# Moving the window one-hot scratch and the float iota used by the edge-chunk builders from SBUF into spare PSUM columns

A Trainium2 kernel in raw Bass, reviewed for correctness before it was run.

## The reference

~~~python
import numpy as np
import jax
import jax.numpy as jnp
def _softmax(x, axis=-1):
    return jax.nn.softmax(x, axis=axis)
def _gelu(x):
    return jax.nn.gelu(x, approximate=True)
def _silu(x):
    return jax.nn.silu(x)
def _sigmoid(x):
    return jax.nn.sigmoid(x)
def _layernorm(x, axis=-1, eps=1e-05):
    m = jnp.mean(x, axis=axis, keepdims=True)
    v = jnp.var(x, axis=axis, keepdims=True)
    return (x - m) / jnp.sqrt(v + eps)
def _scatter_add(tgt, idx, src, axis=0):
    return tgt.at[idx].add(src)
def _segment_sum(src, seg, n):
    return jax.ops.segment_sum(src, seg, n)
kernel_name = 'mk_gnn_resnorm_d2_gnn_r32_2d070c'
def setup_inputs(seed: int=0):
    np.random.seed(seed)
    _w = jnp.asarray
    def _rec_inputs():
        import jax
        import jax.numpy as jnp
        _gk = jax.random.key(seed)
        x = -0.0005121 + 1.001 * jax.random.normal(jax.random.fold_in(_gk, 1), (3125, 64), jnp.float32)
        _s = jax.random.randint(jax.random.fold_in(_gk, 2), (25000,), 0, 3125, jnp.int32)
        _d = jax.random.randint(jax.random.fold_in(_gk, 3), (25000,), 0, 3125, jnp.int32)
        _loop = jnp.arange(3125, dtype=jnp.int32)
        src = jnp.concatenate([_s, _d, _loop])
        dst = jnp.concatenate([_d, _s, _loop])
        _o = jnp.argsort(dst, stable=True)
        src = src[_o]
        dst = dst[_o]
        edge_attr_3 = jax.random.uniform(jax.random.fold_in(_gk, 12), (53125, 3), jnp.float32, 0.0, 0.999999)
        edge_attr_64 = -8.16379e-05 + 0.999858 * jax.random.normal(jax.random.fold_in(_gk, 13), (53125, 64), jnp.float32)
        return (x, src, dst, edge_attr_3, edge_attr_64)
    x, src, dst, edge_attr_3, edge_attr_64 = _rec_inputs()
    def _L0_gnn_setup():
        import jax, jax.numpy as jnp
        import numpy as np
        N, E = (50000, 25000)
        C_IN, C_OUT, DIM, K = (64, 64, 3, 2)
        EPS = 1e-05
        def _spline_basis(edge_attr):
            D = edge_attr.shape[1]
            v = edge_attr * (K - 1)
            k0 = jnp.floor(v)
            frac = v - k0
            k0 = k0.astype(jnp.int32)
            bits = np.stack(np.unravel_index(np.arange(2 ** D), (2,) * D), axis=-1).astype(np.int32)
            bits_f = jnp.asarray(bits, dtype=edge_attr.dtype)
            w = jnp.where(bits_f[None] > 0, frac[:, None, :], 1.0 - frac[:, None, :])
            weights = jnp.prod(w, axis=-1)
            idx_d = jnp.clip(k0[:, None, :] + bits[None], 0, K - 1)
            radix = jnp.asarray(K ** np.arange(D), dtype=jnp.int32)
            idx = jnp.sum(idx_d * radix, axis=-1)
            return (weights, idx)
        key = jax.random.key(seed)
        k1, k2, k3, k4, k5 = jax.random.split(key, 5)
        x = jax.random.normal(k1, (N, C_IN), dtype=jnp.float32)
        edge_index = jax.random.randint(k2, (2, E), 0, N, dtype=jnp.int32)
        edge_attr = jax.random.uniform(k3, (E, DIM), dtype=jnp.float32)
        W = jax.random.normal(k4, (K ** DIM, C_IN, C_OUT), dtype=jnp.float32) * 0.05
        root = jax.random.normal(k5, (C_IN, C_OUT), dtype=jnp.float32) * 0.05
        gamma = jnp.ones((C_OUT,), dtype=jnp.float32)
        beta = jnp.zeros((C_OUT,), dtype=jnp.float32)
        return {'x': x, 'edge_attr': edge_attr, 'W': W, 'root': root, 'gamma': gamma, 'beta': beta, 'edge_index': edge_index}
    _L0_gnn_all = _L0_gnn_setup()
    _L0_gnn_in = {k: v for k, v in _L0_gnn_all.items() if k in ('W', 'root', 'gamma', 'beta')}
    del _L0_gnn_all
    def _L1_gnn_setup():
        import jax, jax.numpy as jnp
        import numpy as np
        N_NODES = 3125
        N_EDGES = 50000
        EMB = 64
        BN_EPS = 1e-05
        key = jax.random.key(seed)
        ks = jax.random.split(key, 8)
        node_feats = jax.random.normal(ks[0], (N_NODES, EMB), dtype=jnp.float32)
        edge_feats = jax.random.normal(ks[1], (N_EDGES, EMB), dtype=jnp.float32)
        src = jax.random.randint(ks[2], (N_EDGES,), 0, N_NODES, dtype=jnp.int32)
        dst = jax.random.randint(ks[3], (N_EDGES,), 0, N_NODES, dtype=jnp.int32)
        lim1 = 1.0 / np.sqrt(EMB)
        lim2 = 1.0 / np.sqrt(2 * EMB)
        W1 = jax.random.uniform(ks[4], (EMB, 2 * EMB), minval=-lim1, maxval=lim1, dtype=jnp.float32)
        b1 = jax.random.uniform(ks[5], (2 * EMB,), minval=-lim1, maxval=lim1, dtype=jnp.float32)
        W2 = jax.random.uniform(ks[6], (2 * EMB, EMB), minval=-lim2, maxval=lim2, dtype=jnp.float32)
        b2 = jax.random.uniform(ks[7], (EMB,), minval=-lim2, maxval=lim2, dtype=jnp.float32)
        bn_gamma = jnp.ones((EMB,), dtype=jnp.float32)
        bn_beta = jnp.zeros((EMB,), dtype=jnp.float32)
        return {'node_feats': node_feats, 'edge_feats': edge_feats, 'src': src, 'dst': dst, 'W1': W1, 'b1': b1, 'W2': W2, 'b2': b2, 'bn_gamma': bn_gamma, 'bn_beta': bn_beta}
    _L1_gnn_all = _L1_gnn_setup()
    _L1_gnn_in = {k: v for k, v in _L1_gnn_all.items() if k in ('W1', 'b1', 'W2', 'b2', 'bn_gamma', 'bn_beta')}
    del _L1_gnn_all
    return {'x': x, 'src': src, 'dst': dst, 'edge_attr_3': edge_attr_3, 'edge_attr_64': edge_attr_64, 'L0_gnn_W': _L0_gnn_in['W'], 'L0_gnn_root': _L0_gnn_in['root'], 'L0_gnn_gamma': _L0_gnn_in['gamma'], 'L0_gnn_beta': _L0_gnn_in['beta'], 'L1_gnn_W1': _L1_gnn_in['W1'], 'L1_gnn_b1': _L1_gnn_in['b1'], 'L1_gnn_W2': _L1_gnn_in['W2'], 'L1_gnn_b2': _L1_gnn_in['b2'], 'L1_gnn_bn_gamma': _L1_gnn_in['bn_gamma'], 'L1_gnn_bn_beta': _L1_gnn_in['bn_beta']}
def reference(x, src, dst, edge_attr_3, edge_attr_64, L0_gnn_W, L0_gnn_root, L0_gnn_gamma, L0_gnn_beta, L1_gnn_W1, L1_gnn_b1, L1_gnn_W2, L1_gnn_b2, L1_gnn_bn_gamma, L1_gnn_bn_beta):
    import jax
    import jax.numpy as jnp
    def _L0_gnn_ref(x, edge_attr, W, root, gamma, beta, edge_index):
        import jax, jax.numpy as jnp
        import numpy as np
        N, E = (50000, 25000)
        C_IN, C_OUT, DIM, K = (64, 64, 3, 2)
        EPS = 1e-05
        def _spline_basis(edge_attr):
            D = edge_attr.shape[1]
            v = edge_attr * (K - 1)
            k0 = jnp.floor(v)
            frac = v - k0
            k0 = k0.astype(jnp.int32)
            bits = np.stack(np.unravel_index(np.arange(2 ** D), (2,) * D), axis=-1).astype(np.int32)
            bits_f = jnp.asarray(bits, dtype=edge_attr.dtype)
            w = jnp.where(bits_f[None] > 0, frac[:, None, :], 1.0 - frac[:, None, :])
            weights = jnp.prod(w, axis=-1)
            idx_d = jnp.clip(k0[:, None, :] + bits[None], 0, K - 1)
            radix = jnp.asarray(K ** np.arange(D), dtype=jnp.int32)
            idx = jnp.sum(idx_d * radix, axis=-1)
            return (weights, idx)
        src, dst = (edge_index[0], edge_index[1])
        Etot = edge_attr.shape[0]
        S = W.shape[0]
        weights, idx = _spline_basis(edge_attr)
        B = jnp.zeros((Etot, S), dtype=x.dtype).at[jnp.arange(Etot)[:, None], idx].add(weights)
        xj = x[src]
        z = (B[:, :, None] * xj[:, None, :]).reshape(Etot, S * x.shape[1])
        msg = z @ W.reshape(S * x.shape[1], W.shape[2])
        agg = jax.ops.segment_sum(msg, dst, num_segments=x.shape[0])
        cnt = jax.ops.segment_sum(jnp.ones((Etot,), dtype=x.dtype), dst, num_segments=x.shape[0])
        out = agg / jnp.maximum(cnt, 1.0)[:, None] + x @ root
        mean = jnp.mean(out, axis=0)
        var = jnp.var(out, axis=0)
        y = (out - mean) * jax.lax.rsqrt(var + EPS) * gamma + beta
        return jax.nn.elu(y)
    def _L1_gnn_ref(node_feats, edge_feats, src, dst, W1, b1, W2, b2, bn_gamma, bn_beta):
        import jax, jax.numpy as jnp
        import numpy as np
        N_NODES = 3125
        N_EDGES = 50000
        EMB = 64
        BN_EPS = 1e-05
        n_nodes = node_feats.shape[0]
        msg = node_feats[src] + edge_feats
        agg = jax.ops.segment_sum(msg, dst, num_segments=n_nodes)
        h = jax.nn.relu(agg @ W1 + b1) @ W2 + b2
        mean = jnp.mean(h, axis=0)
        var = jnp.mean(jnp.square(h - mean), axis=0)
        h = (h - mean) * jax.lax.rsqrt(var + BN_EPS) * bn_gamma + bn_beta
        return h
    edge_index = jnp.stack([src, dst])
    x = _layernorm(x + _L0_gnn_ref(x, edge_attr_3, L0_gnn_W, L0_gnn_root, L0_gnn_gamma, L0_gnn_beta, edge_index), axis=-1)
    x = _layernorm(x + _L1_gnn_ref(x, edge_attr_64, src, dst, L1_gnn_W1, L1_gnn_b1, L1_gnn_W2, L1_gnn_b2, L1_gnn_bn_gamma, L1_gnn_bn_beta), axis=-1)
    return x
_drawn_inputs = setup_inputs
def setup_inputs(seed=0):
    import zlib
    import numpy as np
    out = dict(_drawn_inputs(seed))
    spreads = {'L0_gnn_gamma': (1.0, 0.2),
     'L0_gnn_beta': (0.0, 0.1),
     'L1_gnn_bn_gamma': (1.0, 0.2),
     'L1_gnn_bn_beta': (0.0, 0.1)}
    factors = {'L1_gnn_b1': 3.927, 'L1_gnn_b2': 8.0}
    for name, (base, spread) in spreads.items():
        noise = np.random.default_rng([zlib.crc32(name.encode()), seed]).standard_normal(out[name].shape)
        drawn = base * np.exp(spread * noise) if base else spread * noise
        out[name] = jnp.asarray(drawn.astype(out[name].dtype))
    for name, factor in factors.items():
        out[name] = (out[name] * factor).astype(out[name].dtype)
    return out
~~~

## The kernel before

This version passed the check below.

Parts that the change does not touch are left out, as marked.

~~~python
from contextlib import ExitStack
import concourse.bass as bass
from concourse import mybir
F32 = mybir.dt.float32
I32 = mybir.dt.int32
I16 = mybir.dt.int16
U8 = mybir.dt.uint8
F8 = mybir.dt.float8e4
BF16 = mybir.dt.bfloat16
ALU = mybir.AluOpType
ACT = mybir.ActivationFunctionType
AX = mybir.AxisListType
def gnn_two_layers(nc, x, src, dst, ea3, ea64, wk_d, root_d, gamma0, beta0,
                   w1_d, b1_d, w2_d, b2_d, gamma1, beta1, out):
    P = 128
    N, C = x.shape
    E = src.shape[0]
    NK = wk_d.shape[0]
    HID = w1_d.shape[1]
    D = ea3.shape[1]
    SLOTS = 4
    CH = 8
    T = -(-E // (P * CH * SLOTS)) * CH * SLOTS
    NCH = T // CH
    AHEAD = SLOTS
    STEP = 2
    IDXS = STEP * CH
    GATHERED = CH * 16
    LEAD_TRIPS = 4
    WIN = 12
    KIN = NK + 1
    ZW = KIN * WIN
    RW = CH * WIN
    NR = -(-(N + WIN) // RW)
    NPAD = NR * RW
    PN = 125
    NT = N // PN
    TPB = 7
    NB = -(-NT // TPB)
    NQ = -(-NT // 4)
    FULL = E // P
    REST = E - FULL * P
    BLK = -(-T // P)
    LASTROWS = FULL - (BLK - 1) * P
    TB = T - (BLK - 1) * P
    GROUP = 2
    GWIN = 20
    PAIRS = NT * GWIN
    G = T // GROUP
    GPC = CH // GROUP
    NA = -(-(N + GWIN) // 4) * 4
    MB = 4
    AB = 4 * PN
    NAB = -(-N // AB)
    SPLIT = 3
    HIGH_BITS = -0x0F0F0F10
    COUNT_SCALE = 512.0
    NOWHERE = -8192.0
    MAGIC = 12582912.0
    EPS = 1e-5
    assert N == PN * NT and NB <= 4 and BLK == 4 and D == 3 and NK == 8 and NAB == 7
    assert 0 <= LASTROWS < TB and P == 2 * C and HID == P and FULL == T - 1 and GPC == MB
    ctx = ExitStack()
    with ctx:
        def sb(name, shape, dt=F32):
            return ctx.enter_context(nc.sbuf_tensor(name, shape, dt))
        def sem(name):
            return ctx.enter_context(nc.semaphore(name))
        adj = sb("adj", [P, NT, NA], U8)
        src_col = sb("src_col", [P, T + AHEAD * CH], I32)
        idx = sb("idx", [P, AHEAD * CH], I32)
        dst_col = sb("dst_col", [P, T])
        rel = sb("rel", [P, T + STEP * CH])
        comb = sb("comb", [P, T + STEP * CH])
        srcp = sb("srcp", [P, T + STEP * CH])
        missed_row = sb("missed_row", [P, 1])
        missed_any = sb("missed_any", [1, 2], I32)
        base_f = sb("base_f", [1, T + 1])
        base = sb("base", [1, T], I32)
        turn = sb("turn", [1, G], I32)
        basis = sb("basis", [P, T + STEP * CH, KIN])
        place = adj[:, :, :].rearrange("p t w -> p (t w)").bitcast(F32)
        sizes = [BLK * P * D, BLK * P, BLK * P, D * T * 2, T * 4, T, T, T, T, T, T,
                 BLK * P, BLK * P, N]
        ends = [sum(sizes[:n + 1]) for n in range(len(sizes))]
        lead = NT * NA // 4 - ends[-1]
        (ea3_rows, src_rows_f, dst_rows_f, w_lohi, w_pair, real, missed, missed2, srcf, srcj, steps_bad,
         src_rows, dst_rows, xt) = (
            place[:, lead + e - n:lead + e] for n, e in zip(sizes, ends))
        ea3_rows = ea3_rows.rearrange("p (b e d) -> p b e d", b=BLK, e=P)
        src_rows_f = src_rows_f.rearrange("p (b e) -> p b e", b=BLK)
        dst_rows_f = dst_rows_f.rearrange("p (b e) -> p b e", b=BLK)
        src_rows = src_rows.bitcast(I32).rearrange("p (b e) -> p b e", b=BLK)
        dst_rows = dst_rows.bitcast(I32).rearrange("p (b e) -> p b e", b=BLK)
        w_lohi = w_lohi.rearrange("p (d t s) -> p d t s", d=D, s=2)
        w_pair = w_pair.rearrange("p (t s) -> p t s", s=4)
        whot = sb("whot", [P, 2, CH, ZW])
        ohp = sb("ohp", [P, 2, CH, PN], BF16)
        pair = sb("pair", [P, 2, CH, PAIRS], BF16)
        rows = sb("rows", [P, SLOTS, CH, P])
        z_sb = sb("z_sb", [P, 2, CH, KIN, WIN])
        agg = sb("agg", [P, 2, NPAD])
        x_nm = sb("x_nm", [PN, NT, C])
        u = sb("u", [P, N])
        xt = xt[0:C, :]
        hid = rows[:, :, :, :].rearrange("p s t c -> p (s t c)")[:, 0:N]
        xroot = u[0:PN, 0:NT * C].rearrange("p (t c) -> p t c", c=C)
        ident = sb("ident", [P, P])
        ones = sb("ones", [P, P])
        iota_i = pair[:, 0, 0:2, :].rearrange("p t w -> p (t w)").bitcast(I32)
        iota_h = sb("iota_h", [P, PAIRS], I16)
        iota_f = sb("iota_f", [P, PN])
        hot = sb("hot", [P, CH, WIN])
        wk = sb("wk", [C, NK, C])
        root = sb("root", [C, C])
        w1 = sb("w1", [P, HID])
        w2 = sb("w2", [HID, C])
        b1 = sb("b1", [HID, 1])
        vecs = sb("vecs", [PN, 5, C])
        h = pair[0:PN, :, :, :].rearrange("p s t w -> p (s t w)").bitcast(F32)[:, 0:NT * C].rearrange(
            "p (t c) -> p t c", c=C)
        sq = whot[0:PN, :, :, :].rearrange("p s t w -> p (s t w)")[:, 0:NT * C].rearrange("p (t c) -> p t c", c=C)
        x1 = z_sb[0:PN, :, :, :, :].rearrange("p b t k w -> p (b t k w)")[:, 0:NT * C].rearrange(
            "p (t c) -> p t c", c=C)
        res = xroot
        bank_sums = pair[0:PN, :, :, :].rearrange("p s t w -> p (s t w)").bitcast(F32)[
            :, NT * C:NT * C + 2 * NB * C].rearrange("p (n b c) -> p n b c", n=2, b=NB)
        inv_cnt = sb("inv_cnt", [PN, NT])
        mean = sb("mean", [PN, C])
        var = sb("var", [PN, C])
        std = sb("std", [PN, C])
        scale = sb("scale", [PN, C])
        ln_sum = sb("ln_sum", [PN, NT])
        ln_mean = sb("ln_mean", [PN, NT])
        ln_var = sb("ln_var", [PN, NT])
        ln_std = sb("ln_std", [PN, NT])
        ln_rstd = sb("ln_rstd", [PN, NT])
        over = h.rearrange("p t c -> p (t c)").bitcast(I32)[:, 0:NA // 4]
        over_f = sq.rearrange("p t c -> p (t c)")[:, 0:NA // 4]
        over_row = sb("over_row", [PN, 1])
        fb_idx = sb("fb_idx", [P, 1], I32)
        fb_rel = sb("fb_rel", [P, 2])
        fb_hot = sb("fb_hot", [P, RW])
        fb_whot = rows[:, 1, :, :].rearrange("p t c -> p (t c)")[:, 0:CH * ZW].rearrange(
            "p (t k w) -> p t k w", k=KIN, w=WIN)
        table = basis[0:PN, :, :].rearrange("p t k -> p (t k)").bitcast(BF16)[:, 0:NT * SPLIT * C].rearrange(
            "p (t c) -> p t c", c=SPLIT * C)
        x1_dram = nc.dram_tensor("x1_scratch", (N, C), F32).ap()
        ps = ctx.enter_context(nc.psum_tensor("ps", [P, 8, 512], F32))
        z_ps, t_ps, m_ps = ps[:, 0:2, :], ps[:, 2:4, :], ps[:, 4:4 + MB, :]
        pads_set = sem("pads_set")
        src_loaded, dst_loaded, ea3_loaded = sem("src_loaded"), sem("dst_loaded"), sem("ea3_loaded")
        x_loaded, weights_loaded, vecs_loaded = sem("x_loaded"), sem("weights_loaded"), sem("vecs_loaded")
        pool_step = sem("pool_step")
        ident_ready, iota_ready, ones_ready = sem("ident_ready"), sem("iota_ready"), sem("ones_ready")
        src_f_ready, dst_f_ready = sem("src_f_ready"), sem("dst_f_ready")
        src_turned, dst_turned, ea3_turned = sem("src_turned"), sem("dst_turned"), sem("ea3_turned")
        src_col_ready, dst_col_ready, basis_in = sem("src_col_ready"), sem("dst_col_ready"), sem("basis_in")
        base_ready = sem("base_ready")
        base_spread, missed_ready, missed_summed, flag_ready = (
            sem("base_spread"), sem("missed_ready"), sem("missed_summed"), sem("flag_ready"))
        over_ready, over_summed, over_flag_ready = sem("over_ready"), sem("over_summed"), sem("over_flag_ready")
        xt_turned, xt_ready, xroot_done, xroot_ready = (
            sem("xt_turned"), sem("xt_ready"), sem("xroot_done"), sem("xroot_ready"))
        idx_ready = sem("idx_ready")
        begun = sem("begun")
        gathered = [sem(f"gathered{s}") for s in range(SLOTS)]
        ea_loaded = [sem(f"ea_loaded{s}") for s in range(SLOTS)]
        ea_rest_loaded = sem("ea_rest_loaded")
        hot_ready, whot_ready, oh_ready = sem("hot_ready"), sem("whot_ready"), sem("oh_ready")
        whot_used = sem("whot_used")
        z_done, zsb_ready = sem("z_done"), sem("zsb_ready")
        t_ready, added = sem("t_ready"), sem("added")
        m_ready = sem("m_ready")
        agg_done, adj_kept = sem("agg_done"), sem("adj_kept")
        fb_ea, fb_z, fb_zsb, fb_done = sem("fb_ea"), sem("fb_z"), sem("fb_zsb"), sem("fb_done")
        fb_fetched = [sem("fb0_fetched"), sem("fb1_fetched")]
        fb_idx_ready = [sem("fb0_idx_ready"), sem("fb1_idx_ready")]
        fb_w, fb_t = [sem("fb0_w"), sem("fb1_w")], [sem("fb0_t"), sem("fb1_t")]
        fb_step, fb_added = [sem("fb0_step"), sem("fb1_step")], [sem("fb0_added"), sem("fb1_added")]
        turned0, counts_turned = sem("turned0"), sem("counts_turned")
        counts_read, half_kept, halves_added = sem("counts_read"), sem("half_kept"), sem("halves_added")
        h_ready = [sem("h0_ready"), sem("h1_ready")]
        h_summed = [sem("h0_summed"), sem("h1_summed")]
        sq_summed = [sem("sq0_summed"), sem("sq1_summed")]
        sums_ready = [sem("sums0_ready"), sem("sums1_ready")]
        centred = [sem("centred0"), sem("centred1")]
        squared = [sem("squared0"), sem("squared1")]
        vars_ready = [sem("vars0_ready"), sem("vars1_ready")]
        var_ready = [sem("var0_ready"), sem("var1_ready")]
        std_ready = [sem("std0_ready"), sem("std1_ready")]
        y_ready, exp_ready = sem("y_ready"), sem("exp_ready")
        ln_centred = [sem("ln_centred0"), sem("ln_centred1")]
        ln_squared = [sem("ln_squared0"), sem("ln_squared1")]
        ln_var_ready = [sem("ln_var0_ready"), sem("ln_var1_ready")]
        ln_std_ready = [sem("ln_std0_ready"), sem("ln_std1_ready")]
        x1_ready, x1_stored, out_ready, out_stored = (
            sem("x1_ready"), sem("x1_stored"), sem("out_ready"), sem("out_stored"))
        table_ready, adj_summed = sem("table_ready"), sem("adj_summed")
        u_act_ready, u_dve_ready = sem("u_act_ready"), sem("u_dve_ready")
        hid_ps_ready, hid_ready, h1_ps_ready = sem("hid_ps_ready"), sem("hid_ready"), sem("h1_ps_ready")
        dve_step = sem("dve_step")
        block = ctx.enter_context(nc.Block())
        def upper_halves(a):
            lead = [slice(None)] * (len(a.shape) - 1)
            return a.bitcast(BF16)[(*lead, slice(1, None, 2))]
        def node_major(a):
            return a.rearrange("(t p) c -> p t c", p=PN)
        def quad_tiles(b):
            return range(4 * b, min(4 * b + 4, NT))
        def halves_of(b):
            ts = quad_tiles(b)
            bank, at = (b, 0) if b < NQ - 1 else (7, P)
            return ps[0:PN, bank, at:at + len(ts) * P].rearrange("p (t a c) -> p t a c", a=2, c=C)
        def bank_tiles(b):
            return range(b * TPB, min((b + 1) * TPB, NT))
        ea64_full = ea64[0:FULL * P, :].rearrange("(t p) c -> p t c", p=P)
        adj8 = adj[:, :, :].bitcast(F8)
        @block.sync
        def _(sp):
            sp.wait_ge(pads_set, 3)
            def load_rows(tile, d, loaded, per):
                lead = (BLK - 1) * P * P
                view = d if per == 1 else d.rearrange("e d -> (e d)")
                sp.dma_start(tile[:, 0:BLK - 1], view[0:lead * per].rearrange(
                    "(b r k) -> r b k", b=BLK - 1, r=P)).then_inc(loaded, 16)
                sp.dma_start(tile[0:LASTROWS, BLK - 1], view[lead * per:FULL * P * per].rearrange(
                    "(r k) -> r k", r=LASTROWS)).then_inc(loaded, 16)
                sp.dma_start(tile[LASTROWS:LASTROWS + 1, BLK - 1, 0:REST * per],
                             view[FULL * P * per:E * per].rearrange("(r k) -> r k", r=1)).then_inc(loaded, 16)
            load_rows(src_rows, src, src_loaded, 1)
            load_rows(dst_rows, dst, dst_loaded, 1)
            load_rows(ea3_rows[:, :, :, :].rearrange("p b e d -> p b (e d)"), ea3, ea3_loaded, D)
            sp.dma_start(x_nm[:, :, :], node_major(x)).then_inc(x_loaded, 16)
            sp.dma_start(root[:, :], root_d).then_inc(weights_loaded, 16)
# ... lines 236 to 240 left out
            for n, v in enumerate((gamma0, beta0, b2_d, gamma1, beta1)):
                sp.dma_start(vecs[:, n, :], v.rearrange("(a c) -> a c", a=1).to_broadcast([PN, C])
                             ).then_inc(vecs_loaded, 16)
            def load_ea(c, s):
# ... lines 245 to 316 left out
        def _(pe):
# ... lines 318 to 340 left out
            for g in range(-(-NT // 4)):
                if g >= 2:
                    pe.wait_ge(xt_ready, g - 1)
                for j in range(4 * g, min(4 * g + 4, NT)):
                    last = nc.tensor.transpose(t_ps[0:C, g % 2, (j % 4) * PN:(j % 4 + 1) * PN],
                                               x_nm[:, j, :], ident[0:PN, 0:PN])
                last.then_inc(xt_turned, 1)
# ... lines 348 to 357 left out
            def count_pairs(c, g, n, par=0):
                t = g * GROUP + n
                if n == 0:
                    if t % (CH // 2) == 0:
                        pe.wait_ge(oh_ready, c * 2 + (t // (CH // 2) + 1))
                    pe.wait_ge(adj_kept, c * GPC + (g + 1))
                return nc.tensor.matmul(m_ps[0:PN, g, 0:PAIRS], ohp[:, par, t, :], pair[:, par, t, :],
                                        start=(n == 0), stop=(n == GROUP - 1), skip_group_check=True)
            def carry_over(c, g, par):
# ... lines 367 to 373 left out
            def sum_ea(par, z_of):
                nc.tensor.matmul(t_ps[C:P, par, RW:2 * RW], ident[:, C:P], z_of[:, :, NK, :],
                                 start=True, stop=True)
            def through_kernels(par, z_of, ready):
                for k in range(NK):
                    low = C * (k % 2)
                    last = nc.tensor.matmul(t_ps[low:low + C, par, 0:RW], wk[:, k, :], z_of[0:C, :, k, :],
                                            start=(k < 2), stop=(k >= NK - 2))
                last.then_inc(ready, 1)
            def count_edges(par, hot_of):
                return nc.tensor.matmul(t_ps[0:C, par, RW:2 * RW], upper_halves(ones[:, 0:C]),
                                        upper_halves(hot_of)[:, :, NK * WIN:ZW], start=True, stop=True)
            pe.wait_ge(t_ready, 2)
            count_pairs(0, 0, 0)
            count_pairs(0, 0, 1).then_inc(m_ready, 1)
            count_pairs(0, 1, 0)
            count_pairs(0, 1, 1)
            def chunk(i, s, first=False):
# ... lines 392 to 396 left out
                for t in range(CH):
# ... lines 398 to 412 left out
                    if t == CH // 2 - 1 and not first:
                        pe.wait_ge(zsb_ready, c * 2 + 2)
                        sum_ea(prev, z_sb[:, prev, :, :, :])
                        through_kernels(prev, z_sb[:, prev, :, :, :], t_ready)
                pe.wait_ge(added, c * CH + CH)
                count_edges(par, whot[:, par, :, :]).then_inc(whot_used, 1)
# ... lines 419 to 424 left out
            sum_ea(1, z_sb[:, 1, :, :, :])
            through_kernels(1, z_sb[:, 1, :, :, :], t_ready)
            flag = pe.value_load(missed_any[0:1, 0:1], min_val=0, max_val=1 << 30)
            with pe.If(flag > 0):
# ... lines 429 to 465 left out
            def adj_part(b, j):
                return adj8[0:PN, j, b * AB:min((b + 1) * AB, N)]
            def sum_part(b, low):
                return ps[low:low + C, b, 0:min(AB, N - b * AB)]
            for tb in range(NB):
                pe.wait_ge(table_ready, tb + 1)
# ... lines 472 to 486 left out
            with pe.If(flag1 > 0):
                with pe.Fori(0, T) as t:
                    with pe.Fori(0, NR) as r:
                        n = t * NR + r
                        pe.wait_ge(fb_fetched[1], t * 16 + 16)
                        pe.wait_ge(fb_w[1], n + 1)
                        nc.tensor.matmul(ps[C:P, 7, 0:RW], rows[:, 0, 0, 0:C], fb_hot[:, :],
                                         start=True, stop=True).then_inc(fb_t[1], 1)
            def hid_bank(b):
                return (7, 0)[b % 2]
            for b in range(NAB):
                n = min(AB, N - b * AB)
# ... lines 499 to 512 left out
        def _(act):
# ... lines 514 to 519 left out
            for g in range(-(-NT // 4)):
                act.wait_ge(xt_turned, g + 1)
                n = min(4, NT - 4 * g) * PN
                nc.scalar.copy(xt[:, 4 * g * PN:4 * g * PN + n], t_ps[0:C, g % 2, 0:n]).then_inc(xt_ready, 1)
            act.wait_ge(xroot_done, 1)
            for b in range(NB):
# ... lines 526 to 537 left out
            def keep_z(c, par, half):
                if half == 0:
                    act.wait_ge(t_ready, c + 1)
                act.wait_ge(z_done, c * 2 + (2 * SLOTS + half + 1))
                n = CH // 2
# ... lines 543 to 625 left out
        def _(dve):
# ... lines 627 to 630 left out
                dve.wait_ge(dve_step, steps[0])
            nc.vector.memset(src_rows[0:TB, BLK - 1, :], 0).then_inc(pads_set, 1)
            nc.vector.memset(dst_rows[0:TB, BLK - 1, :], int(NOWHERE)).then_inc(pads_set, 1)
            nc.vector.memset(ea3_rows[0:TB, BLK - 1, :, :], 0.0).then_inc(pads_set, 1)
            nc.vector.memset(ones[:, :], 1.0).then_inc(ones_ready, 1)
            nc.vector.memset(base_f[0:1, T:T + 1], float(N))
            nc.vector.memset(fb_rel[:, :], 0.0).then_inc(z_done, 2 * SLOTS)
            nc.vector.memset(agg[:, :, :], 0.0)
            dve.wait_ge(src_loaded, 48)
            nc.vector.tensor_copy(src_rows_f[:, 0:BLK - 1, :], src_rows[:, 0:BLK - 1, :])
            nc.vector.tensor_copy(src_rows_f[0:TB, BLK - 1, :], src_rows[0:TB, BLK - 1, :]).then_inc(src_f_ready, 1)
            dve.wait_ge(dst_loaded, 48)
            nc.vector.tensor_copy(dst_rows_f[:, 0:BLK - 1, :], dst_rows[:, 0:BLK - 1, :])
            nc.vector.tensor_copy(dst_rows_f[0:TB, BLK - 1, :], dst_rows[0:TB, BLK - 1, :]).then_inc(dst_f_ready, 1)
            dve.wait_ge(src_turned, 1)
            nc.vector.tensor_copy(src_col[:, T:T + AHEAD * CH], ps[:, 4, 0:AHEAD * CH])
            nc.vector.tensor_copy(srcf[:, :], ps[:, 4, 0:T])
            nc.vector.tensor_copy(src_col[:, 0:T], ps[:, 4, 0:T]).then_inc(src_col_ready, 1)
            dve.wait_ge(dst_turned, 1)
            nc.vector.tensor_copy(base_f[0:1, 0:T], ps[0:1, 5, 0:T]).then_inc(base_ready, 1)
            nc.vector.tensor_copy(base[0:1, 0:T], ps[0:1, 5, 0:T])
            nc.vector.tensor_copy(dst_col[:, :], ps[:, 5, 0:T]).then_inc(dst_col_ready, 1)
            nc.vector.memset(basis[:, :, NK], 1.0)
            nc.vector.memset(basis[:, T:T + STEP * CH, 0:NK], 0.0)
            nc.vector.memset(comb[:, T:T + STEP * CH], -1.0)
            nc.vector.memset(srcp[:, T:T + STEP * CH], 0.0)
            nc.vector.memset(rel[:, T:T + STEP * CH], -1.0)
            dve.wait_ge(src_col_ready, 1)
            then_wait(nc.vector.tensor_scalar(srcj[:, :], srcf[:, :], 1.0 / PN, -0.496, ALU.mult, ALU.add))
            then_wait(nc.vector.tensor_scalar(srcj[:, :], srcj[:, :], MAGIC, -MAGIC, ALU.add, ALU.add))
            nc.vector.scalar_tensor_tensor(out=srcp[:, 0:T], in0=srcj[:, :], scalar=-float(PN), in1=srcf[:, :],
                                           op0=ALU.mult, op1=ALU.add)
            dve.wait_ge(base_ready, 1)
            dve.wait_ge(dst_col_ready, 1)
            dve.wait_ge(base_spread, 1)
            then_wait(nc.vector.tensor_tensor(rel[:, 0:T], dst_col[:, :], ps[:, 6, 0:T], ALU.subtract))
            group_rel = missed2.rearrange("p (g n) -> p g n", n=GROUP)
            then_wait(nc.vector.tensor_tensor(
                group_rel, dst_col[:, :].rearrange("p (g n) -> p g n", n=GROUP),
                ps[:, 6, 0:T].rearrange("p (g n) -> p g n", n=GROUP)[:, :, 0:1].to_broadcast([P, G, GROUP]),
                ALU.subtract))
            then_wait(nc.vector.scalar_tensor_tensor(out=comb[:, 0:T], in0=srcj[:, :], scalar=float(GWIN),
                                                     in1=missed2[:, :], op0=ALU.mult, op1=ALU.add))
            then_wait(nc.vector.tensor_scalar(real[:, :], dst_col[:, :], 0.0, None, ALU.is_ge))
            nc.vector.scalar_tensor_tensor(out=missed[:, :], in0=rel[:, 0:T], scalar=0.0, in1=real[:, :],
                                           op0=ALU.is_lt, op1=ALU.mult)
            nc.vector.tensor_tensor(missed2[:, :], dst_col[:, :], ps[:, 4, 0:T], ALU.is_gt)
            group_step = steps_bad[0:1, 0:G]
            then_wait(nc.vector.tensor_tensor(group_step, base_f[0:1, GROUP:T + 1:GROUP], base_f[0:1, 0:T:GROUP],
                                              ALU.subtract))
            then_wait(nc.vector.tensor_scalar(turn[0:1, :], group_step, 0.0, float(GWIN - 1), ALU.max, ALU.min))
            then_wait(nc.vector.tensor_scalar(group_step, group_step, float(GWIN - 1), None, ALU.is_gt))
            then_wait(nc.vector.tensor_tensor(missed[0:1, 0:G], missed[0:1, 0:G], group_step, ALU.add))
            then_wait(nc.vector.tensor_tensor(srcf[0:1, :], base_f[0:1, 1:T + 1], base_f[0:1, 0:T], ALU.subtract))
            then_wait(nc.vector.tensor_tensor(missed[:, :], missed[:, :], missed2[:, :], ALU.add))
            nc.vector.tensor_scalar(steps_bad[0:1, :], srcf[0:1, :], 1.0, None, ALU.is_lt)
            then_wait(nc.vector.tensor_scalar(srcf[0:1, :], srcf[0:1, :], float(WIN - 1), None, ALU.is_gt))
            then_wait(nc.vector.tensor_tensor(missed[0:1, :], missed[0:1, :], steps_bad[0:1, :], ALU.add))
            then_wait(nc.vector.tensor_tensor(missed[0:1, :], missed[0:1, :], srcf[0:1, :], ALU.add))
            then_wait(nc.vector.tensor_tensor(missed[0:1, 0:1], missed[0:1, 0:1], base_f[0:1, 0:1], ALU.add))
            nc.vector.reduce_sum(missed_row[:, :], missed[:, :], axis=AX.X).then_inc(missed_ready, 1)
            dve.wait_ge(missed_summed, 1)
            nc.vector.tensor_copy(missed_any[0:1, 0:1], ps[0:1, 5, 0:1]).then_inc(flag_ready, 1)
            for d in range(D):
                dve.wait_ge(ea3_turned, d + 1)
                last = nc.vector.tensor_scalar(w_lohi[:, d, :, 1], ps[:, (0, 1, 7)[d], 0:T], 0.0, 1.0,
                                               ALU.max, ALU.min)
            last.then_inc(basis_in, 1)
            dve.wait_ge(basis_in, 1)
            then_wait(nc.vector.tensor_scalar(w_lohi[:, :, :, 0], w_lohi[:, :, :, 1], -1.0, 1.0, ALU.mult, ALU.add))
            for hi in range(2):
                last = nc.vector.tensor_tensor(w_pair[:, :, 2 * hi:2 * hi + 2], w_lohi[:, 0, :, :],
                                               w_lohi[:, 1, :, hi:hi + 1].to_broadcast([P, T, 2]), ALU.mult)
            then_wait(last)
            for hi in range(2):
                last = nc.vector.tensor_tensor(basis[:, 0:T, 4 * hi:4 * hi + 4], w_pair[:, :, :],
                                               w_lohi[:, 2, :, hi:hi + 1].to_broadcast([P, T, 4]), ALU.mult)
            then_wait(last)
            dve.wait_ge(iota_ready, 1)
            nc.vector.tensor_copy(iota_f[:, :], iota_i[:, 0:PN])
            then_wait(nc.vector.tensor_copy(iota_h[:, :], iota_i[:, 0:PAIRS]))
            def each(v, n):
                return v.rearrange("p (t a) -> p t a", a=1).to_broadcast([P, v.shape[-1], n])
            def iota_to(n, tiles):
                return iota_f[:, 0:n].rearrange("p (a w) -> p a w", a=1).to_broadcast([P, tiles, n])
            def build_weights(c, par):
                dve.wait_ge(whot_ready, c)
                nc.vector.tensor_tensor(hot[:, :, :], iota_to(WIN, CH), each(rel[:, bass.ds(c * CH, CH)], WIN), ALU.is_equal
                                        ).then_inc(hot_ready, 1)
                dve.wait_ge(whot_used, c)
                dve.wait_ge(hot_ready, c + 1)
                nc.vector.tensor_tensor(
                    whot[:, par, :, :].rearrange("p t (k w) -> p t k w", k=KIN),
                    hot[:, :, :].rearrange("p t (a w) -> p t a w", a=1).to_broadcast([P, CH, KIN, WIN]),
                    basis[:, bass.ds(c * CH, CH), :].rearrange("p t (k a) -> p t k a", a=1
                                                               ).to_broadcast([P, CH, KIN, WIN]),
                    ALU.mult).then_inc(whot_ready, 1)
            def build_pairs(c, par, half):
                n = CH // 2
                for t in range(half * n, (half + 1) * n):
                    nc.vector.tensor_scalar(pair[:, par, t, :], iota_h[:, :], comb[:, bass.ds(c * CH + t, 1)], None,
                                            ALU.is_equal)
                nc.vector.tensor_tensor(ohp[:, par, half * n:(half + 1) * n, :], iota_to(PN, n),
                                        each(srcp[:, bass.ds(c * CH + half * n, n)], PN), ALU.is_equal
                                        ).then_inc(oh_ready, 1)
            def starts_of(c, ts):
                return [dve.value_load(bass.AP(base, offset=c * CH + t, ap=[[T, 1], [1, 1]])) for t in ts]
            def add_windows(c, par, at):
                dve.wait_ge(t_ready, c + 3)
                for t in range(CH):
                    view = bass.AP(agg, offset=at[t], ap=[[2 * NPAD, P], [NPAD, 2], [1, WIN]])
                    dve.wait_ge(added, c * CH + (t + 2 * CH))
                    nc.vector.tensor_tensor(
                        view, view, t_ps[:, par, 0:2 * RW].rearrange("p (a w) -> p a w", a=2)[:, :, t * WIN:(t + 1) * WIN],
                        ALU.add).then_inc(added, 1)
            nc.vector.memset(fb_hot[:, :], 0.0).then_inc(added, 2 * CH)
            dve.wait_ge(xroot_ready, 1)
            nc.vector.memset(adj[0:PN, :, N:NA], 0).then_inc(adj_kept, MB)
            nc.vector.memset(fb_rel[:, :], 0.0).then_inc(zsb_ready, 2)
            nc.vector.memset(over_row[:, :], 0.0).then_inc(whot_used, 1)
            nc.vector.memset(t_ps, 0.0).then_inc(t_ready, 2)
            for c in range(STEP):
                for half in range(2):
                    build_pairs(c, c, half)
                build_weights(c, c)
            def two_chunks(i, first=False):
                for par in range(STEP):
                    c, after, before = i * STEP + par, i * STEP + (par + STEP), i * STEP + (par - 1)
                    adds = not (first and par == 0)
                    dve.wait_ge(m_ready, c * GPC + (GPC // 2 + 1))
                    if adds:
                        at = starts_of(before, range(CH // 2))
                    build_pairs(after, par, 0)
                    if adds:
                        at += starts_of(before, range(CH // 2, CH))
                        add_windows(before, 1 - par, at)
                    dve.wait_ge(m_ready, c * GPC + (GPC + 1))
                    build_pairs(after, par, 1)
                    build_weights(after, par)
            two_chunks(0, first=True)
            with nc.Fori(1, NCH // STEP, engines=[dve.engine], head_slot={dve.engine: 0}) as i:
                two_chunks(i)
            add_windows(NCH - 1, 1, starts_of(NCH - 1, range(CH)))
            dve.wait_ge(added, T + 2 * CH)
            dve.sem_inc(agg_done, 1)
            def all_ranges(t, layer, into, of):
                nc.vector.tensor_copy(fb_rel[:, 0:1], dst_col[:, bass.ds(t, 1)]).then_inc(fb_step[layer], 1)
                with dve.Fori(0, NR) as r:
                    n = t * NR + r
                    dve.wait_ge(fb_step[layer], n + t + 1)
                    one_hot = nc.vector.tensor_scalar(fb_hot[:, :], iota_f[:, 0:RW], fb_rel[:, 0:1], None, ALU.is_equal)
                    one_hot.then_inc(fb_step[layer], 1)
                    dve.wait_ge(fb_step[layer], n + t + 2)
                    if layer == 0:
                        for w in range(CH):
                            last = nc.vector.tensor_tensor(
                                fb_whot[:, w, :, :],
                                fb_hot[:, w * WIN:(w + 1) * WIN].rearrange("p (a n) -> p a n", a=1
                                                                           ).to_broadcast([P, KIN, WIN]),
                                basis[:, bass.ds(t, 1), :].rearrange("p a k -> p k a").to_broadcast([P, KIN, WIN]),
                                ALU.mult)
                        last.then_inc(fb_w[0], 1)
                    else:
                        dve.sem_inc(fb_w[1], 1)
                    nc.vector.tensor_scalar(fb_rel[:, 0:1], fb_rel[:, 0:1], float(-RW), None, ALU.add)
                    dve.wait_ge(fb_t[layer], n + 1)
                    view = into(r)
                    nc.vector.tensor_tensor(view, view, of, ALU.add).then_inc(fb_added[layer], 1)
                    dve.wait_ge(fb_added[layer], n + 2)
            flag = dve.value_load(missed_any[0:1, 0:1], min_val=0, max_val=1 << 30)
            with dve.If(flag > 0):
                dve.wait_ge(agg_done, 1)
                nc.vector.memset(agg[:, :, :], 0.0).then_inc(fb_added[0], 1)
                dve.wait_ge(fb_added[0], 1)
                with dve.Fori(0, T) as t:
                    all_ranges(t, 0, lambda r: agg[:, :, bass.ds(r * RW, RW)],
                               t_ps[:, 0, 0:2 * RW].rearrange("p (a w) -> p a w", a=2))
            dve.sem_inc(agg_done, 1)
            def tiles_of(a, b):
                ts = bank_tiles(b)
                return a[:, ts[0]:ts[-1] + 1, :]
            def spread(v, b):
                return v.rearrange("p (a c) -> p a c", a=1).to_broadcast([PN, len(bank_tiles(b)), C])
            def per_node(v, b):
                ts = bank_tiles(b)
                return v[:, ts[0]:ts[-1] + 1].rearrange("p (t a) -> p t a", a=1).to_broadcast([PN, len(ts), C])
            def sum_tiles(of, n, b, done):
                nc.vector.tensor_reduce(bank_sums[:, n, b, :], tiles_of(of, b).rearrange("p t c -> p c t"),
                                        AX.X, ALU.add).then_inc(done, 1)
            def batch_norm(layer, gamma, beta):
                dve.wait_ge(sums_ready[layer], 1)
                then_wait(nc.vector.tensor_scalar(mean[:, :], ps[0:PN, 6, 0:C], 1.0 / N, None, ALU.mult))
                for b in range(NB):
                    nc.vector.tensor_tensor(tiles_of(h, b), tiles_of(h, b), spread(mean[:, :], b),
                                            ALU.subtract).then_inc(centred[layer], 1)
                for b in range(NB):
                    dve.wait_ge(squared[layer], b + 1)
                    sum_tiles(sq, 1, b, sq_summed[layer])
                dve.wait_ge(vars_ready[layer], 1)
                nc.vector.tensor_scalar(var[:, :], ps[0:PN, 7, 0:C], 1.0 / N, EPS, ALU.mult, ALU.add
                                        ).then_inc(var_ready[layer], 1)
                dve.wait_ge(std_ready[layer], 1)
                then_wait(nc.vector.reciprocal(std[:, :], std[:, :]))
                then_wait(nc.vector.tensor_tensor(scale[:, :], std[:, :], gamma, ALU.mult))
                for b in range(NB):
# ... lines 836 to 920 left out
            with dve.If(flag1 > 0):
# ... lines 922 to 924 left out
                with dve.Fori(0, T) as t:
                    all_ranges(t, 1, lambda r: agg[C:P, 1, bass.ds(r * RW, RW)], ps[C:P, 7, 0:RW])
                dve.sem_inc(fb_done, 1)
            for b in range(NAB):
# ... lines 929 to 946 left out
_INS = ["x", "src", "dst", "edge_attr_3", "edge_attr_64", "L0_gnn_W", "L0_gnn_root", "L0_gnn_gamma",
        "L0_gnn_beta", "L1_gnn_W1", "L1_gnn_b1", "L1_gnn_W2", "L1_gnn_b2", "L1_gnn_bn_gamma", "L1_gnn_bn_beta"]
def kernel(**inputs):
# ... lines 950 to 954 left out
    for name in _INS:
        a = np.ascontiguousarray(inputs[name])
        arrays[f"in_{name}"] = a
        args.append(nc.dram_tensor(f"in_{name}", a.shape, mybir.dt.from_np(a.dtype), kind="ExternalInput").ap())
    out = nc.dram_tensor("out", inputs["x"].shape, F32, kind="ExternalOutput").ap()
    gnn_two_layers(nc, *args, out)
    got = run_bass_kernel_spmd(nc, [arrays], core_ids=[0])
    return got.results[0]["out"]
~~~

## The change

The Vector engine's one-hot builders for each edge chunk read two SBUF tensors, so they compete with GpSimd for the shared SBUF read interface. The change places the scratch `hot` and a copy of the iota, `iota_p`, in columns of PSUM banks 2 and 3 that the kernel-product tiles `t_ps` leave free. Each builder then has one PSUM input and one SBUF input, and the SBUF tensor `hot` is freed. The initial clear of `t_ps` is narrowed to the columns in use, and the iota is copied in once before the chunk loop.

~~~diff
--- before.py
+++ after.py
@@ -109,9 +109,8 @@
         ones = sb("ones", [P, P])
         iota_i = pair[:, 0, 0:2, :].rearrange("p t w -> p (t w)").bitcast(I32)
         iota_h = sb("iota_h", [P, PAIRS], I16)
         iota_f = sb("iota_f", [P, PN])
-        hot = sb("hot", [P, CH, WIN])
         wk = sb("wk", [C, NK, C])
         root = sb("root", [C, C])
         w1 = sb("w1", [P, HID])
         w2 = sb("w2", [HID, C])
@@ -147,8 +146,10 @@
             "p (t c) -> p t c", c=SPLIT * C)
         x1_dram = nc.dram_tensor("x1_scratch", (N, C), F32).ap()
         ps = ctx.enter_context(nc.psum_tensor("ps", [P, 8, 512], F32))
         z_ps, t_ps, m_ps = ps[:, 0:2, :], ps[:, 2:4, :], ps[:, 4:4 + MB, :]
+        hot = ps[:, 2, 320:320 + CH * WIN].rearrange("p (t w) -> p t w", w=WIN)
+        iota_p = ps[:, 3, 320:320 + PN]
         pads_set = sem("pads_set")
         src_loaded, dst_loaded, ea3_loaded = sem("src_loaded"), sem("dst_loaded"), sem("ea3_loaded")
         x_loaded, weights_loaded, vecs_loaded = sem("x_loaded"), sem("weights_loaded"), sem("vecs_loaded")
         pool_step = sem("pool_step")
@@ -711,9 +712,9 @@
             then_wait(nc.vector.tensor_copy(iota_h[:, :], iota_i[:, 0:PAIRS]))
             def each(v, n):
                 return v.rearrange("p (t a) -> p t a", a=1).to_broadcast([P, v.shape[-1], n])
             def iota_to(n, tiles):
-                return iota_f[:, 0:n].rearrange("p (a w) -> p a w", a=1).to_broadcast([P, tiles, n])
+                return iota_p[:, 0:n].rearrange("p (a w) -> p a w", a=1).to_broadcast([P, tiles, n])
             def build_weights(c, par):
                 dve.wait_ge(whot_ready, c)
                 nc.vector.tensor_tensor(hot[:, :, :], iota_to(WIN, CH), each(rel[:, bass.ds(c * CH, CH)], WIN), ALU.is_equal
                                         ).then_inc(hot_ready, 1)
@@ -747,9 +748,10 @@
             dve.wait_ge(xroot_ready, 1)
             nc.vector.memset(adj[0:PN, :, N:NA], 0).then_inc(adj_kept, MB)
             nc.vector.memset(fb_rel[:, :], 0.0).then_inc(zsb_ready, 2)
             nc.vector.memset(over_row[:, :], 0.0).then_inc(whot_used, 1)
-            nc.vector.memset(t_ps, 0.0).then_inc(t_ready, 2)
+            nc.vector.memset(t_ps[:, :, 0:2 * RW], 0.0).then_inc(t_ready, 2)
+            then_wait(nc.vector.tensor_copy(iota_p, iota_f[:, :]))
             for c in range(STEP):
                 for half in range(2):
                     build_pairs(c, c, half)
                 build_weights(c, c)
~~~

## The check

The check is the build for the chip, then a run in the instruction-level simulator with its race detector on. The run must end, and the outputs must be finite and agree with the reference within bounds. The ways it can end:

A. it passes
B. a data race: two accesses to the same memory (SBUF, PSUM or DRAM) that nothing orders, a PSUM bank conflict among them
C. a semaphore race: a wait that different increments can meet, or an increment or clear that is not ordered with a wait and can change what the wait sees
D. deadlock or hang: instructions wait on each other for ever, whether the build finds the cycle, the simulator stops, or the run times out
E. NaN or inf turns up in an output or on the way
F. wrong values: finite, but they differ from the reference by more than the check allows
G. a read of memory that was never written or still holds another tile's data, or an access out of bounds
H. the build refuses the kernel: no space, an operand or instruction that the hardware rules do not allow, or a check of the builder such as low-precision accumulation
I. the chip stops the program with an error

## The review, before the run

**Column layout.** `RW = CH * WIN = 96`, so PE results in `t_ps` occupy columns 0:192 of banks 2 and 3. `hot` takes bank 2, columns 320:416, and `iota_p` takes bank 3, columns 320:445. Both fit in 512 fp32 columns, and no bytes overlap in the main loop. The earlier x transposes use columns up to 500, but `dve.wait_ge(xroot_ready, 1)` precedes the new writes. Safe by address.

**Operand rules.** Each changed `tensor_tensor` has one PSUM input: `iota_p` with `rel` or `srcp`, and `hot` with `basis`. The only PSUM outputs are fp32. Slices, broadcasts and rearranges keep their former shapes. Safe.

**Initialisation and same-engine order.** `iota_p` is written under `then_wait` before any builder runs. `hot` is fully written before each read, ordered by `dve.wait_ge(hot_ready, c + 1)`. Its rewrite waits on `dve.wait_ge(whot_ready, c)`. Safe.

**Written bits.** A `start=True` matmul clears bits over the bank, not data. The old kernel already relied on this: `through_kernels` starts groups after `count_edges` filled columns 96:192. `hot` and `iota_p` keep their values.

**Semaphore counts.** `t_ready` still starts at 2 and `whot_used` at 1. The extra `then_wait` is counted outside the loops. No count changes.

**Bank sharing.** This is the weak area. The Trainium skill's "PSUM — Partial Sum Buffer" page says a TensorE write and a VectorE access to the same bank and quadrant collide even at disjoint columns. They must be ordered by bank, not by address.

The old code satisfied this. `add_windows` reads a bank only after `t_ready`, and PE writes it again only after `pe.wait_ge(added, c * CH + CH)`. For chunk c+1 that wait is 8c+16, exactly the total after `add_windows(c-1)`. The new accesses have no such pairing.

1. `build_pairs(after, par, 0)` reads `iota_p` in bank 3 on every chunk, gated only by `m_ready >= 4c+3`. In chunk c, PE runs `sum_ea(prev, ...)` and `through_kernels(prev, ...)` at `t == CH // 2 - 1`. For even c, `prev` is 1, so nine matmuls write bank 3, across all four quadrants. DVE waits for `t_ready` only later, inside `add_windows`. PE waits on `zsb_ready`, which ACT raises. Nothing visible orders this 500-element read against those writes.

2. `build_pairs(after, par, 1)` reads bank 3 after `m_ready >= 4c+5`. For odd c, `count_edges(c)` writes `t_ps[0:C, 1, RW:2 * RW]`, also bank 3, at the end of the same chunk. Its `added` wait is satisfied by windows added two chunks earlier, so it does not wait for this read.

3. `build_weights(after, par)` writes `hot` in bank 2 before it reaches `dve.wait_ge(whot_used, c)`. For even c, `count_edges(c)` writes bank 2 and is what raises `whot_used`. The wait therefore protects `whot` but comes too late for `hot`.

4. After that wait, the multiply reads `hot` in bank 2 over 8 × 9 × 12 = 864 elements. PE moves on to chunk c+1, whose mid-chunk `through_kernels` writes bank 2 when c is even. Its weights for c+1 were built a chunk earlier, so no visible wait ties it to this multiply.

The loop runs 52 chunks in 26 double trips, so each pattern recurs many times. The builders are meant to overlap PE, so real overlap is likely. Some PE chunk lines are left out, but the diff adds no wait on PE.

**Numerics.** Comparisons and products use the same fp32 values. If the bank overlap goes unreported, the values should match.

**Fallback.** The flagged branches still use the SBUF `iota_f`. Unaffected.

The least trusted place is `iota_to` reading bank 3 from `build_pairs`, closely followed by the `hot` write in bank 2. The remaining route to a pass is a race detector that compares bytes only.

Chances: A 14%, B 76%, C 1%, D 1%, E 1%, F 3%, G 1%, H 2%, I 1%.

Forecast: B

## The result

The version failed with a data race.

~~~text
PsumBankConflict: PSUM bank conflict (core 0): PE WRITE(ps) and the earlier DVE WRITE(ps) both use PSUM bank 2, partitions 0-31, and nothing orders them: the earlier instruction is DVE instruction #83 and engine PE is only synchronized with DVE instructions through #77. Two engines may not access one 2048-byte PSUM bank within the same 32-partition quadrant at the same time, reads included and whether or not their bytes overlap (here partitions 0-127 on DVE and 0-63 on PE): the bank is one single-ported RAM per partition and the hardware does not arbitrate. On trn2 the NEFF runs to completion and NRT reports TRAINIUM_NC_ERROR_TYPE_PSUM_COLLISION (NRT_EXEC_COMPLETED_WITH_ERR, code 1004), a colliding read can return corrupted data and a colliding Activation or DVE write is mostly dropped; measured for every pairing of a PE write, an Activation read or write and a DVE read or write in one block, clean across quadrants and across banks. Order the two with a semaphore wait, or put them on different banks. (neuron-cc's scheduler fences such pairs, in a pass concourse does not run; Tile serializes the accesses to each PSUM bank.)
Prior Instruction I-2645 : DVE TensorTensor wait:S[whot_ready]>=1 out=[dt.float32@ps_set+1344:[[4096, 128], [1, 96]]] in=[dt.float32@ps_set+1856:[[4096, 128], [0, 8], [1, 12]], dt.float32@rel_set+8:[[432, 128], [1, 8], [0, 12]]] op=AluOpType.is_equal  update:S[hot_ready]++1
Current Instruction I-741 :  PE Matmult wait:S[added]>=8 out=[dt.float32@ps_set+1120:[[4096, 64], [1, 96]]] in=[dt.bfloat16@whot_set+193:[[3456, 128], [216, 8], [2, 12]], dt.bfloat16@ones_set+1:[[256, 128], [2, 64]]] start_tensor_calc=True stop_tensor_calc=True tile_size=(128, 64) tile_position=(0, 0)  update:S[whot_used]++1
~~~

## The repair

A later version passed the same check. Against the failing version:

~~~diff
--- before.py
+++ after.py
@@ -104,18 +104,19 @@
         u = sb("u", [P, N])
         xt = xt[0:C, :]
         hid = rows[:, :, :, :].rearrange("p s t c -> p (s t c)")[:, 0:N]
         xroot = u[0:PN, 0:NT * C].rearrange("p (t c) -> p t c", c=C)
         ident = sb("ident", [P, P])
         ones = sb("ones", [P, P])
         iota_i = pair[:, 0, 0:2, :].rearrange("p t w -> p (t w)").bitcast(I32)
         iota_h = sb("iota_h", [P, PAIRS], I16)
         iota_f = sb("iota_f", [P, PN])
+        hot = sb("hot", [P, CH, WIN])
         wk = sb("wk", [C, NK, C])
         root = sb("root", [C, C])
         w1 = sb("w1", [P, HID])
         w2 = sb("w2", [HID, C])
         b1 = sb("b1", [HID, 1])
         vecs = sb("vecs", [PN, 5, C])
         h = pair[0:PN, :, :, :].rearrange("p s t w -> p (s t w)").bitcast(F32)[:, 0:NT * C].rearrange(
             "p (t c) -> p t c", c=C)
         sq = whot[0:PN, :, :, :].rearrange("p s t w -> p (s t w)")[:, 0:NT * C].rearrange("p (t c) -> p t c", c=C)
@@ -141,20 +142,18 @@
         fb_rel = sb("fb_rel", [P, 2])
         fb_hot = sb("fb_hot", [P, RW])
         fb_whot = rows[:, 1, :, :].rearrange("p t c -> p (t c)")[:, 0:CH * ZW].rearrange(
             "p (t k w) -> p t k w", k=KIN, w=WIN)
         table = basis[0:PN, :, :].rearrange("p t k -> p (t k)").bitcast(BF16)[:, 0:NT * SPLIT * C].rearrange(
             "p (t c) -> p t c", c=SPLIT * C)
         x1_dram = nc.dram_tensor("x1_scratch", (N, C), F32).ap()
         ps = ctx.enter_context(nc.psum_tensor("ps", [P, 8, 512], F32))
         z_ps, t_ps, m_ps = ps[:, 0:2, :], ps[:, 2:4, :], ps[:, 4:4 + MB, :]
-        hot = ps[:, 2, 320:320 + CH * WIN].rearrange("p (t w) -> p t w", w=WIN)
-        iota_p = ps[:, 3, 320:320 + PN]
         pads_set = sem("pads_set")
         src_loaded, dst_loaded, ea3_loaded = sem("src_loaded"), sem("dst_loaded"), sem("ea3_loaded")
         x_loaded, weights_loaded, vecs_loaded = sem("x_loaded"), sem("weights_loaded"), sem("vecs_loaded")
         pool_step = sem("pool_step")
         ident_ready, iota_ready, ones_ready = sem("ident_ready"), sem("iota_ready"), sem("ones_ready")
         src_f_ready, dst_f_ready = sem("src_f_ready"), sem("dst_f_ready")
         src_turned, dst_turned, ea3_turned = sem("src_turned"), sem("dst_turned"), sem("ea3_turned")
         src_col_ready, dst_col_ready, basis_in = sem("src_col_ready"), sem("dst_col_ready"), sem("basis_in")
         base_ready = sem("base_ready")
@@ -707,56 +706,56 @@
                 last = nc.vector.tensor_tensor(basis[:, 0:T, 4 * hi:4 * hi + 4], w_pair[:, :, :],
                                                w_lohi[:, 2, :, hi:hi + 1].to_broadcast([P, T, 4]), ALU.mult)
             then_wait(last)
             dve.wait_ge(iota_ready, 1)
             nc.vector.tensor_copy(iota_f[:, :], iota_i[:, 0:PN])
             then_wait(nc.vector.tensor_copy(iota_h[:, :], iota_i[:, 0:PAIRS]))
             def each(v, n):
                 return v.rearrange("p (t a) -> p t a", a=1).to_broadcast([P, v.shape[-1], n])
             def iota_to(n, tiles):
-                return iota_p[:, 0:n].rearrange("p (a w) -> p a w", a=1).to_broadcast([P, tiles, n])
+                return iota_f[:, 0:n].rearrange("p (a w) -> p a w", a=1).to_broadcast([P, tiles, n])
             def build_weights(c, par):
                 dve.wait_ge(whot_ready, c)
                 nc.vector.tensor_tensor(hot[:, :, :], iota_to(WIN, CH), each(rel[:, bass.ds(c * CH, CH)], WIN), ALU.is_equal
                                         ).then_inc(hot_ready, 1)
                 dve.wait_ge(whot_used, c)
                 dve.wait_ge(hot_ready, c + 1)
                 nc.vector.tensor_tensor(
                     whot[:, par, :, :].rearrange("p t (k w) -> p t k w", k=KIN),
                     hot[:, :, :].rearrange("p t (a w) -> p t a w", a=1).to_broadcast([P, CH, KIN, WIN]),
                     basis[:, bass.ds(c * CH, CH), :].rearrange("p t (k a) -> p t k a", a=1
                                                                ).to_broadcast([P, CH, KIN, WIN]),
                     ALU.mult).then_inc(whot_ready, 1)
             def build_pairs(c, par, half):
                 n = CH // 2
                 for t in range(half * n, (half + 1) * n):
                     nc.vector.tensor_scalar(pair[:, par, t, :], iota_h[:, :], comb[:, bass.ds(c * CH + t, 1)], None,
                                             ALU.is_equal)
-                nc.vector.tensor_tensor(ohp[:, par, half * n:(half + 1) * n, :], iota_to(PN, n),
-                                        each(srcp[:, bass.ds(c * CH + half * n, n)], PN), ALU.is_equal
-                                        ).then_inc(oh_ready, 1)
+                for t in range(half * n, (half + 1) * n):
+                    last = nc.vector.tensor_scalar(ohp[:, par, t, :], iota_h[:, 0:PN], srcp[:, bass.ds(c * CH + t, 1)],
+                                                   None, ALU.is_equal)
+                last.then_inc(oh_ready, 1)
             def starts_of(c, ts):
                 return [dve.value_load(bass.AP(base, offset=c * CH + t, ap=[[T, 1], [1, 1]])) for t in ts]
             def add_windows(c, par, at):
                 dve.wait_ge(t_ready, c + 3)
                 for t in range(CH):
                     view = bass.AP(agg, offset=at[t], ap=[[2 * NPAD, P], [NPAD, 2], [1, WIN]])
                     dve.wait_ge(added, c * CH + (t + 2 * CH))
                     nc.vector.tensor_tensor(
                         view, view, t_ps[:, par, 0:2 * RW].rearrange("p (a w) -> p a w", a=2)[:, :, t * WIN:(t + 1) * WIN],
                         ALU.add).then_inc(added, 1)
             nc.vector.memset(fb_hot[:, :], 0.0).then_inc(added, 2 * CH)
             dve.wait_ge(xroot_ready, 1)
             nc.vector.memset(adj[0:PN, :, N:NA], 0).then_inc(adj_kept, MB)
             nc.vector.memset(fb_rel[:, :], 0.0).then_inc(zsb_ready, 2)
             nc.vector.memset(over_row[:, :], 0.0).then_inc(whot_used, 1)
-            nc.vector.memset(t_ps[:, :, 0:2 * RW], 0.0).then_inc(t_ready, 2)
-            then_wait(nc.vector.tensor_copy(iota_p, iota_f[:, :]))
+            nc.vector.memset(t_ps, 0.0).then_inc(t_ready, 2)
             for c in range(STEP):
                 for half in range(2):
                     build_pairs(c, c, half)
                 build_weights(c, c)
             def two_chunks(i, first=False):
                 for par in range(STEP):
                     c, after, before = i * STEP + par, i * STEP + (par + STEP), i * STEP + (par - 1)
                     adds = not (first and par == 0)
                     dve.wait_ge(m_ready, c * GPC + (GPC // 2 + 1))
~~~

## Which parts matter

Each of these was run through the same check:

- only the part of the repair at lines 113 to 113 (from `wk = sb("wk", [C, NK, C])`) of the failing version: failed with a data race, as before
- only the part of the repair at lines 716 to 716 (from `return iota_p[:, 0:n].rearrange("p (a w) -> p a w", a=1).to_broadcast(`) of the failing version: failed with a data race, as before
- only the part of the repair at lines 734 to 736 (from `nc.vector.tensor_tensor(ohp[:, par, half * n:(half + 1) * n, :], iota_`) of the failing version: failed with a data race, as before
- only the part of the repair at lines 752 to 753 (from `nc.vector.memset(t_ps[:, :, 0:2 * RW], 0.0).then_inc(t_ready, 2)`) of the failing version: failed with a data race ("RaceCondition: Single-core race (core 0) / READ(ps) without proper synchronization with prior op WRITE(ps) which is DVE instruction #59, but this READ is only synchronized with DVE instructions through #54. / Prior Instruction I-2616 : DVE Memset out=[dt.float32@ps_set+1024:[[4096, 128], [1, 1024]]] mode=Const constant=0  update:S[t_ready]+=2")
- the repair without its part at lines 150 to 151 (from `hot = ps[:, 2, 320:320 + CH * WIN].rearrange("p (t w) -> p t w", w=WIN`) of the failing version: failed with a data race ("RaceCondition: Single-core race (core 0) / WRITE(ps) without proper synchronization with prior op WRITE(ps) which is DVE instruction #59, but this WRITE is only synchronized with DVE instructions through #54. / Prior Instruction I-2616 : DVE Memset out=[dt.float32@ps_set+1024:[[4096, 128], [1, 1024]]] mode=Const constant=0  update:S[t_ready]+=2")
- the repair without its part at lines 734 to 736 (from `nc.vector.tensor_tensor(ohp[:, par, half * n:(half + 1) * n, :], iota_`) of the failing version: passed the check

## Why

The change put DVE scratch into PSUM banks that PE also writes, and added no wait between the two engines. The causing lines are `hot = ps[:, 2, 320:320 + CH * WIN]...` and the write of `hot` in `build_weights`.

**The two instructions.**
- The DVE one writes `ps_set+1344`. That is 1024 + 320, so `hot` in bank 2. It reads `rel_set+8`, so `c * CH` is 8 and c is 1. This is `build_weights(1, 1)` in the priming loop `for c in range(STEP)`.
- The PE one writes `ps_set+1120`, which is bank 2, columns 96:192, on 64 partitions. It reads `whot_set+193` and waits for `added` at 8. This is `count_edges` on `whot` slot 0 with c = 0.

**The numbers 83 and 77.** One partial run reports the `t_ps` memset, which sits at the same place in the failing version, as DVE #59. Counting on:
- the iota copy is #60;
- chunk 0's pairs are #61–70, and its `hot` and `whot` are #71 and #72;
- chunk 1's first half of pairs ends with the `ohp` write at #77, which raises `oh_ready` to 3;
- the second half is #78–82, and chunk 1's `hot` write is #83.

PE is therefore ordered only after that `ohp` write, which fits its wait for chunk 1's first pairs.

**Why no other wait covers it.**
- `added` starts at 16 (`.then_inc(added, 2 * CH)`), so PE's wait for 8 passes without any window being added.
- On the DVE side, `hot` is written before `dve.wait_ge(whot_used, c)`. For c = 1 that wait is met by the initial increment on `over_row`, not by `count_edges(0)`.

PE and DVE can thus be in bank 2, partitions 0–31, at once. The columns are disjoint, but that does not matter under the bank rule.

**The repair.** It cures the fault. `hot` is an SBUF tensor again and the builders read the SBUF iotas `iota_f` and `iota_h`, so they no longer touch the `t_ps` banks. The old memset and the ordered reads in `add_windows` remain.

The runs of parts show:
- Line 113 alone fails as before, because the later line 150 rebinds `hot` to PSUM.
- Line 716 alone fails as before, because `hot` stays in bank 2.
- Lines 734–736 alone fail as before, and the repair without them passes. The rewrite of the `ohp` builder is not part of the cure.
- Lines 752–753 alone fail with a different race. The full-width memset now covers the scratch columns, the iota copy and its `then_wait` are gone, and a later DVE read of `ps` is not ordered after the memset.
- The repair without lines 150–151 fails likewise, on a write of `ps` against that memset. It stops on that race, so it does not show the bank conflict again.

**Not settled.** No run kept `iota_p` in bank 3 with `hot` back in SBUF. By the bank rule its reads should conflict with PE's bank 3 writes, but this is not run. Nor does any run show whether the narrower memset would also pass once both scratch areas are gone.

## On a chip

Yes, whenever the two accesses overlap in time. The Trainium skill's page "PSUM — Partial Sum Buffer" says the hardware does not arbitrate such a pair: the run ends with status 1004, and a colliding VectorE write is mostly dropped, so `hot` could keep old contents or take PE's data, and spoil the edge weights. How often the overlap would occur on a chip is not shown.

## The review in hindsight

The forecast was right. The deciding step was to test ordering by bank rather than by address: "The new accesses have no such pairing." Item 3 named the right buffer and the right PE instruction, the `hot` write in bank 2 against `count_edges`, and saw that the write comes before `dve.wait_ge(whot_used, c)`.

There is a small flaw. The four listed pairs come from `two_chunks` only, and the priming loop `for c in range(STEP)` was not traced. The reported pair lies there: the `hot` write of `build_weights(1, 1)` against `count_edges` of chunk 0. Item 3 pairs `count_edges(c)` with the builder of chunk c + 2, where the late `whot_used` wait would at least cover it. In the reported pair that wait is already met by the initial increment, so moving the write behind it would not have helped.

The place named as least trusted was the bank 3 read of `iota_p`. The tool reported bank 2 first, and no run isolates bank 3.

## What to carry to other kernels

When scratch moves into unused columns of a PSUM bank, list every engine that touches that bank and order each pair by bank and 32-partition quadrant. Disjoint columns give no protection.

Trace the priming code before the loop as well as the loop: initial semaphore increments can satisfy waits there before the other engine has done anything.

A clear that spans a whole bank also covers scratch placed in it, and needs a wait before the next access to that scratch even on the same engine, as two of the partial runs show.
